# A change to a kernel

A Trainium2 kernel in raw Bass. Each change is traced through the code before it is run; then its result is given, and at the end why.

## The inputs

From the reference program:

~~~python
kernel_name = 'mk_audio_tower_d1_tok_audfeat1024_r4_6f4d16'
~~~

The reference program's inputs, by name, type and shape:

~~~text
x: float32 [8, 750, 256]
L0_tok_conv_w: float32 [256, 256, 2]
L0_tok_conv_b: float32 [256]
L0_tok_ln_gamma: float32 [256]
L0_tok_ln_beta: float32 [256]
L0_attn_Wq: float32 [1024, 256]
L0_attn_Wk: float32 [256, 256]
L0_attn_Wv: float32 [256, 256]
L0_attn_Wo: float32 [256, 1024]
L0_ffn_wg1: float32 [256, 64]
L0_ffn_bg1: float32 [64]
L0_ffn_wg2: float32 [64, 8]
L0_ffn_w_in: float32 [8, 256, 512]
L0_ffn_w_out: float32 [8, 512, 256]
~~~

## The kernel

This version passes the check below. Parts that the changes do not touch are left out, as marked.

~~~python
import concourse.bass as bass
from concourse import mybir
from contextlib import ExitStack
F32 = mybir.dt.float32
F32R = mybir.dt.float32r
I32 = mybir.dt.int32
U32 = mybir.dt.uint32
ALU = mybir.AluOpType
ACT = mybir.ActivationFunctionType
AX = mybir.AxisListType
BATCHES, FRAMES, DM = 8, 750, 256
SEQ = FRAMES // 2
P = 128
TT = -(-SEQ // P)
LAST = SEQ - (TT - 1) * P
QW = SEQ + SEQ % 2
TOK = BATCHES * SEQ
HEADS, KV, HD = 16, 4, 64
PAIRS = HEADS // 2
WINDOW = 256
SOFTCAP = 30.0
SCALE = HD ** -0.5
EPS = 1e-5
EXPERTS, HID, TOPK, GATE = 8, 512, 2, 64
CAP = TOK + P
ROW = DM + 2
FT = (TOK * TOPK + EXPERTS * (P - 1)) // P
NOWHERE = EXPERTS * CAP
OFF = 1 << 20
UNROLL = 6
HALVES = (slice(0, HID // 2), slice(HID // 2, HID))
LISTED = BATCHES - 2
FIRST = 24
REST = FT - FIRST
EW = 4 * 2 * HID
DURING = 4
# ... lines 37 to 40 left out
REG = W0 + W2
assert REG == 2 * W1 and REG <= 512
LAG = 2
NP_ = 4
LATE_PAIRS = {1: PAIRS - 2, 4: PAIRS - 1}
LOWER, UPPER = slice(0, 64), slice(64, 128)
NR = 4
SR = 8
SW = QW // SR
assert QW % SR == 0
AT_TRANSPOSES, AT_HIDDEN, AT_LOGITS, AT_SLOTS = 2, 4, 5, 7
SPLITS = [(e, half) for e in range(EXPERTS) for half in range(2)]
SPLIT_FROM = 4
EARLY_Q = 6
QKV = ["k0", "k1"] + [f"q{j}" for j in range(EARLY_Q)] + ["v0", "v1", "v2"]
LATE_QS = [f"q{j}" for j in range(EARLY_Q, PAIRS)]
WO = ["w0", "w1", "w2"]
XT = ["xt0", "xt1", "xt2"]
CV = ["cv0", "cv1", "cv2"]
X2T = ["x2t0", "x2t1"]
XNT = ["xnt0", "xnt1"]
RK = ["tri", "tot"]
def jobs_of(back, front, attention=True):
    out = list(QKV) if attention else []
    out += XT if front else []
    out += LATE_QS if attention else []
    out += CV if front else []
    out += WO if back else []
    out += X2T + ["g", "l"] if back else []
    out += XNT if front else []
    out += RK if back else []
    return out
PER_TURN = len(jobs_of(True, True))
assert PER_TURN % 3 == 0
PROLOGUE = XT + CV + XNT
FIRST_JOB = PER_TURN - len(PROLOGUE) - len(jobs_of(False, True))
class Turn:
# ... lines 78 to 93 left out
    def bank(self, name):
        if not self.attention and self.b == BATCHES and name not in WO:
            return 2
        return (self.bank_start + self.local[name]) % 3
    def before(self, name):
        return self.base + (self.local[name] - FIRST_JOB)
    def upto(self, name):
        return self.base + (self.local[name] - FIRST_JOB + 1)
def turns(engine_loop, body):
    body(Turn(0))
    body(Turn(1))
    with engine_loop(2, BATCHES - 1) as b:
        body(Turn(b))
    body(Turn(BATCHES - 1))
def front_done(b):
    behind = 0 if isinstance(b, int) and b <= 1 else len(RK)
    return Turn(b).base - (FIRST_JOB + behind)
def recip_uses(n, p):
    per_batch = PAIRS // NR
    if isinstance(n, int):
        return n // PAIRS * per_batch + p // NR + 1
    return (n - p) // NR + (p // NR + 1)
def sent(b):
    return b * (16 * TOPK * TT)
class Link:
    def __init__(self, sem, engine):
        self.sem, self.engine, self.n = sem, engine, 0
    def __call__(self, instruction):
        instruction.then_inc(self.sem, 1)
        self.n = self.n + 1
        self.engine.wait_ge(self.sem, self.n)
def build(nc, x, conv_w, conv_b, gamma, beta, wq, wk, wv, wo, wg1, bg1, wg2, w_in, w_out, xs, ys, rs_dram, out):
    ctx = ExitStack()
    with ctx:
        def sem(name):
            return ctx.enter_context(nc.semaphore(name))
        def sb(stack, name, shape, dt=F32):
            return stack.enter_context(nc.sbuf_tensor(name, shape, dt))
        keep = ctx
# ... lines 133 to 138 left out
        wg2_sb = sb(keep, "wg2_sb", [GATE, EXPERTS])
        ident = sb(keep, "ident", [P, P])
        before_m = sb(keep, "before_m", [P, P])
        ones_m = sb(keep, "ones_m", [P, P])
        stats3 = sb(keep, "stats3", [P, TT, 6])
        mv3 = sb(keep, "mv3", [P, TT, 2])
        ve3 = sb(keep, "ve3", [P, TT])
        rstd3 = sb(keep, "rstd3", [P, TT])
        minus_half = sb(keep, "minus_half", [P, TT])
        mx = sb(keep, "mx", [P, TT, 1])
        shifted = sb(keep, "shifted", [P, TT, EXPERTS])
        expd = sb(keep, "expd", [P, TT, EXPERTS])
        denom = sb(keep, "denom", [P, TT, 1])
        rdenom = sb(keep, "rdenom", [P, TT, 1])
        probs = sb(keep, "probs", [P, TT, EXPERTS])
        top8 = sb(keep, "top8", [P, TT, 8])
        idx8 = sb(keep, "idx8", [P, TT, 8], U32)
        idxf = sb(keep, "idxf", [P, TT, TOPK])
        iota8 = sb(keep, "iota8", [P, TT, EXPERTS])
        hot0 = sb(keep, "hot0", [P, TT, EXPERTS])
        hot1 = sb(keep, "hot1", [P, TT, EXPERTS])
        hots = sb(keep, "hots", [P, TT, EXPERTS])
        chosen = sb(keep, "chosen", [P, TT, EXPERTS])
        valid8 = sb(keep, "valid8", [P, TT, EXPERTS])
        beyond = sb(keep, "beyond", [P, TT, TOPK])
        carry = sb(keep, "carry", [P, TT + 1, EXPERTS])
        carry0 = sb(keep, "carry0", [P, EXPERTS])
        rank = sb(keep, "rank", [P, TT, EXPERTS])
        pick0 = sb(keep, "pick0", [P, TT, EXPERTS])
        pick1 = sb(keep, "pick1", [P, TT, EXPERTS])
        slotf = sb(keep, "slotf", [P, TT, TOPK])
        slotg = sb(keep, "slotg", [P, TT, TOPK])
        slot = sb(keep, "slot", [P, TT, TOPK], I32)
        place = sb(keep, "place", [P, TT, TOPK])
        padi = sb(keep, "padi", [1, EXPERTS], I32)
        cntf = sb(keep, "cntf", [P, EXPERTS])
        cnti = sb(keep, "cnti", [P, EXPERTS], I32)
        cnts = sb(keep, "cnts", [P, EXPERTS], I32)
        tilesf = sb(keep, "tilesf", [P, EXPERTS])
        starts = sb(keep, "starts", [P, EXPERTS])
        done = sb(keep, "done", [P, EXPERTS])
        onward = sb(keep, "onward", [P, EXPERTS])
        ends = sb(keep, "ends", [P, EXPERTS])
        lag_rows = sb(keep, "lag_rows", [P, EXPERTS])
        iota_j = sb(keep, "iota_j", [1, FT])
        tile_j = sb(keep, "tile_j", [1, FT])
        total1 = sb(keep, "total1", [1, 1])
        over = sb(keep, "over", [1, FT, EXPERTS])
        expf = sb(keep, "expf", [1, FT])
        rowf = sb(keep, "rowf", [1, FT])
        rowg = sb(keep, "rowg", [1, FT])
        past = sb(keep, "past", [1, FT])
        rowh = sb(keep, "rowh", [1, FT])
        table = sb(keep, "table", [1, 2, FT], I32)
        pad_rows = sb(keep, "pad_rows", [P, ROW])
        tick_dve = sb(keep, "tick_dve", [1, 1])
# ... lines 195 to 256 left out
        ps = ctx.enter_context(nc.psum_tensor("ps", [P, 8, 512], F32))
        S_BANK, O_BANK, G_BANK = 0, 3, 5
# ... lines 259 to 267 left out
        drained = sem("drained")
# ... lines 269 to 303 left out
        exp_lo = sem("exp_lo")
# ... lines 305 to 321 left out
        def general(turn, name, width=512):
            at = 256 if not turn.attention and name == RK[1] else 0
            return ps[:, G_BANK + turn.bank(name), at:min(at + width, 512)]
        def h_tile(b, t):
            return h_all[:, bass.ds((b * TT + t) * DM, DM)]
        def h_batch(b):
            return h_all[:, bass.ds(b * (TT * DM), TT * DM)].rearrange("p (t d) -> p t d", t=TT)
        def weight(e, half, low):
            return ew[:, e * EW + (2 * half + low) * 2 * HID:e * EW + (2 * half + low + 1) * 2 * HID]
        def load_expert(engine, e, half):
            engine.dma_start(weight(e, half, 1).bitcast(F32).rearrange("p (c o) -> p c o", c=2 + 2 * half),
                             (w_in, w_out)[half][e, :, :].rearrange("(c p) o -> p c o", p=P)
                             ).then_inc(raw_in[e][half], 16)
        stage = prob[:, :, :].rearrange("p n c -> p (n c)")
        ST_CONV, ST_Q = 0, 4 * DM
        ST_KV = ST_Q + 2 * HEADS * HD
        @block.sync
        def _(sp):
            def load_x(b):
                sp.dma_start(x_sb[:, 0:TT - 1, :],
                             x[bass.ds(b, 1), 0:(TT - 1) * P, :].rearrange("a (t p) f -> p (a t) f", p=P)
                             ).then_inc(x_in, 16)
                sp.dma_start(x_sb[0:LAST, TT - 1, :],
                             x[bass.ds(b, 1), (TT - 1) * P:SEQ, :].rearrange("a p f -> p (a f)")).then_inc(x_in, 16)
            sp.wait_ge(consts, 1)
            load_x(0)
# ... lines 348 to 359 left out
            def next_x(b):
                sp.wait_ge(drained, Turn(b - 2).upto(XT[-1]))
                sp.wait_ge(x_summed, b)
                load_x(b)
# ... lines 364 to 366 left out
            def spread_sums(n, slot):
                sp.wait_ge(raised[0], n + 1)
                sp.dma_start(sums[0:SR, slot, :], ring[64:65, slot, 0, :]).then_inc(sums_in[slot], 16)
                sp.wait_ge(raised[1], n + 1)
                sp.dma_start(sums[SR:2 * SR, slot, :], ring[0:1, slot, 1, :]).then_inc(sums_in[slot], 16)
            def write_recip(n, p):
                sp.wait_ge(rsums_ready, n + 1)
                sp.dma_start(rs_dram[p % NR, :, :].rearrange("s (r c) -> (s r) c", r=SR),
                             rsums[:, p % NR, :]).then_inc(rsums_out[p % NR], 16)
            def spread_recip(n, p):
                slot = p % NR
                sp.wait_ge(rsums_out[slot], recip_uses(n, p) * 16)
                for half in range(2):
                    sp.dma_start(recip[64 * half:64 * half + 64, slot, :],
                                 rs_dram[slot, half, :].partition_broadcast(64)).then_inc(recip_in[slot], 16)
# ... lines 382 to 407 left out
            def load_rows(j, u, reuse):
                row = sp.value_load(table[0:1, 1, bass.ds(j, 1)], min_val=0, max_val=NOWHERE)
                if reuse is not None:
                    sp.wait_ge(y_out[u], reuse)
                sp.dma_start(xt_rows[:, u, :], xs[bass.ds(row, P), :]).then_inc(rows_in[u], 16)
            def load_six(i):
                for u in range(UNROLL):
                    load_rows(i * UNROLL + u, u, i * 16)
# ... lines 416 to 420 left out
            for half in range(2):
                load_expert(sp, 6, half)
            sp.wait_ge(filled, Turn(BATCHES).upto("w2"))
            for half in range(2):
                load_expert(sp, 7, half)
# ... lines 426 to 428 left out
            for e in range(EXPERTS):
                row = sp.value_load(padi[0:1, e:e + 1], min_val=0, max_val=NOWHERE - P)
                sp.dma_start(xs[bass.ds(row, P), :], pad_rows[:, :]).then_inc(pad_done, 16)
            sp.wait_ge(table_ready, 2)
            sp.wait_ge(pad_done, 16 * (EXPERTS + 1))
# ... lines 434 to 446 left out
        def _(pool):
            g = nc.gpsimd
            link = Link(pool_link, pool)
            def tick(before):
                pool.wait_ge(ticked, before + 1)
                g.tensor_tensor(tick_pool[:, :], eps_c[0:1, 0:1], eps_c[0:1, 0:1], ALU.add).then_inc(ticked, 1)
            g.memset(x_sb[:, TT - 1, :], 0.0).then_inc(consts, 1)
            g.memset(tick_pool[:, :], 0.0).then_inc(ticked, 1)
# ... lines 455 to 493 left out
            def rstd(which, mv, ve, r, count):
                pool.wait_ge(var_ready[which], count)
                link(g.tensor_tensor(ve[:, :], mv[:, :, 1], eps_c[:, :], ALU.add))
                g.tensor_tensor(r[:, :], ve[:, :], minus_half[:, :], ALU.pow).then_inc(rstd_ready[which], 1)
            def front_sum(b):
                pool.wait_ge(x_in, 32 * (b + 1))
                if not isinstance(b, int) or b > 0:
                    pool.wait_ge(z_ready, b)
                g.tensor_tensor(xsum[:, :, :], x_sb[:, :, 0:DM], x_sb[:, :, DM:2 * DM], ALU.add
                                ).then_inc(x_summed, 1)
                pool.wait_ge(x_summed, b + 1)
                g.tensor_tensor(xsum[:, :, :], xsum[:, :, :],
                                bias2[:, :].unsqueeze(1).to_broadcast([P, TT, DM]),
                                ALU.add).then_inc(xsum_ready, 1)
            def front_affine(b):
                pool.wait_ge(z_ready, b + 1)
                link(g.tensor_tensor(xsum[:, :, :], y_sb[:, :, :],
                                     gamma_b[:, :].unsqueeze(1).to_broadcast([P, TT, DM]), ALU.mult))
                g.tensor_tensor(h_batch(b), xsum[:, :, :],
                                beta_b[:, :].unsqueeze(1).to_broadcast([P, TT, DM]),
                                ALU.add).then_inc(h1_ready, 1)
            def front(b):
                rstd(0, mv1, ve1, rstd1, b + 1)
                front_affine(b)
                rstd(1, mv2, ve2, rstd2, b + 1)
            def dispatch(b, tiles=0):
                pool.wait_ge(slots_ready, b + 1)
                pool.wait_ge(copy_ready, b + 1)
                tick(b + tiles)
                for t in range(TT):
                    for k in range(TOPK):
                        g.indirect_dma_start(
                            out=xs, out_offset=bass.IndirectOffsetOnAxis(ap=slot[:, t, k:k + 1], axis=0),
                            in_=payload[:, k, t, :], in_offset=None,
                            bounds_check=EXPERTS * CAP - 1, oob_is_err=False).then_inc(scattered, 16)
            def divide(n, p):
                slot = p % NR
                pool.wait_ge(recip_in[slot], recip_uses(n, p) * 32)
                for half in range(2):
                    rows = slice(64 * half, 64 * half + 64)
                    last = g.tensor_tensor(ot[rows, p, :], ring[rows, slot, half, :], recip[rows, slot, :], ALU.mult)
                last.then_inc(normed, 1)
# ... lines 536 to 540 left out
            def late_divides(b, all_rows_end):
                all_rows_end()
                for p in (PAIRS - 2, PAIRS - 1):
                    divide(b * PAIRS + p, p)
                pool.wait_ge(normed, (b + 1) * PAIRS)
            def turn(tn):
# ... lines 547 to 550 left out
                if tn.back:
                    late_divides(b - 1, lambda: pool.wait_ge(xsum_ready, b + 2) if tn.front else None)
                if not isinstance(b, int) or b > 1:
                    dispatch(b - 2)
# ... lines 555 to 580 left out
            def scatter(j_done, u):
                pool.wait_ge(fy_done, j_done)
                last_dispatched = not isinstance(j_done, int) or j_done > AT_SLOTS + 1
                tick(j_done + (BATCHES - 1 if last_dispatched else BATCHES - 2))
                g.indirect_dma_start(
                    out=ys.rearrange("t (k d) -> (t k) d", k=TOPK),
                    out_offset=bass.IndirectOffsetOnAxis(ap=xt_rows[:, u, DM:DM + 1].bitcast(I32), axis=0),
                    in_=y_rows[:, u, :], in_offset=None,
                    bounds_check=TOPK * TOK - 1, oob_is_err=False).then_inc(y_out[u], 16)
# ... lines 590 to 597 left out
        def _(act):
            s = nc.scalar
            F = ACT.Copy
# ... lines 601 to 603 left out
            s.activation(cwh[:, :, :].rearrange("p c o -> p (c o)"), stage[:, ST_CONV:ST_Q], F
                         ).then_inc(split_hi, 1)
            def hi(tn, name, dst, width, src=None):
                act.wait_ge(filled, tn.upto(name))
                s.activation(dst, general(tn, name, width) if src is None else src, F).then_inc(hi_done, 1)
            def xt_hi(tn):
                for t in range(TT):
                    hi(tn, XT[t], xth[:, t, :], 512)
            def xnt_hi(tn):
                for c in range(2):
                    hi(tn, XNT[c], xnh[:, c, :], TT * P)
# ... lines 615 to 620 left out
            def raise_a(n, p):
                act.wait_ge(pv_done, 2 * n + 1)
                if not isinstance(n, int) or n >= NR:
                    act.wait_ge(normed, n - (NR - 1))
                s.activation(ring[:, p % NR, 0, :], ps[:, O_BANK, 0:QW], F).then_inc(raised[0], 1)
            def q_hi(tn, j):
                act.wait_ge(filled, tn.upto(f"q{j}"))
                src = general(tn, f"q{j}", QW)
                s.activation(qs[LOWER, 0, j, :], src[LOWER, :], F)
                s.activation(qs[UPPER, 1, j, :], src[UPPER, :], F).then_inc(hi_done, 1)
            def turn(tn):
                b = tn.b
                for c in range(2):
                    act.wait_ge(filled, tn.upto(f"k{c}"))
                    src = general(tn, f"k{c}", TT * P)
                    for own, other, g in ((LOWER, UPPER, 2 * c), (UPPER, LOWER, 2 * c + 1)):
# ... lines 637 to 644 left out
                for p in range(PAIRS):
# ... lines 646 to 671 left out
                    if isinstance(b, int) and b == BATCHES - 1 and LAG <= p < LAG + DURING:
                        if p == LAG:
                            act.wait_ge(filled, tn.upto(LATE_QS[-1]))
                            act.wait_ge(h1_ready, BATCHES)
                        for half in range(2):
# ... lines 677 to 679 left out
            def copy_rows(b):
                act.wait_ge(xn2_ready, b + 1)
                s.activation(payload[:, 1, :, 0:DM], payload[:, 0, :, 0:DM], F).then_inc(copy_ready, 1)
            def gate(tn):
                act.wait_ge(filled, tn.upto("g"))
                s.activation(gate_t[:, :], general(tn, "g", TT * P)[0:GATE, :], ACT.Gelu,
                             bias=bg1_sb[:, 0:1]).then_inc(gate_ready, 1)
            def router_exp(b):
                act.wait_ge(shift_ready, b + 1)
                s.activation(expd[:, :, :], shifted[:, :, :], ACT.Exp).then_inc(expd_ready, 1)
            def expert_hi(e, half):
                act.wait_ge(raw_in[e][half], 16)
                s.activation(weight(e, half, 0), weight(e, half, 1).bitcast(F32), F).then_inc(exp_hi, 1)
# ... lines 693 to 698 left out
            def beside(j):
                if j == AT_TRANSPOSES:
                    copy_rows(BATCHES - 1)
                if j == AT_HIDDEN:
                    gate(last)
                if j == AT_LOGITS + 1:
                    router_exp(BATCHES - 1)
            def fx_high(n, u):
                act.wait_ge(fx_filled, n + 1)
                s.activation(fxh[:, u % 2, :], ps[:, u % 2, 0:2 * P], F).then_inc(fx_hi, 1)
            def gelu(n, u):
                act.wait_ge(fh_filled, n + 1)
                s.activation(act_h[:, u % 2, :], ps[:, 2 + u % 2, :], ACT.Gelu).then_inc(gelued, 1)
            def ft_high(n, u):
                for half, cols in enumerate(HALVES):
                    act.wait_ge(ft_filled, n * 2 + (half + 1))
                    s.activation(fhh[:, u % 2, cols], ps[:, 4 + half, 0:HID // 2], F).then_inc(ft_hi, 1)
            def six(base, more):
                for u in range(UNROLL):
                    j = base + u
                    if isinstance(j, int):
                        beside(j)
                    ft_high(j, u)
                    if more or u + 1 < UNROLL:
                        gelu(j + 1, u + 1)
                    if more or u + 2 < UNROLL:
                        fx_high(j + 2, u + 2)
# ... lines 726 to 741 left out
        def _(dve):
            v = nc.vector
            link = Link(dve_link, dve)
            def tick():
                return v.memset(tick_dve[:, :], 0.0)
            def split_low(dst_lo, src, hi_ap, count):
                dve.wait_ge(split_hi, count)
                v.tensor_tensor(dst_lo, src, hi_ap.bitcast(F32), ALU.subtract).then_inc(split_lo, 1)
            split_low(cwl[:, :, :].rearrange("p c o -> p (c o)"), stage[:, ST_CONV:ST_Q],
                      cwh[:, :, :].rearrange("p c o -> p (c o)"), 1)
            def lo(tn, name, dst, hi_ap, width, nth):
                dve.wait_ge(hi_done, nth)
                v.tensor_tensor(dst, general(tn, name, width), hi_ap.bitcast(F32),
                                ALU.subtract).then_inc(drained, 1)
            def hi_count(b, k):
                return b * 15 + (5 + k)
            def xt_lo(tn, first):
                for t in range(TT):
                    lo(tn, XT[t], xtl[:, t, :], xth[:, t, :], 512, first + t + 1)
            def xnt_lo(tn, first):
                for c in range(2):
                    lo(tn, XNT[c], xnl[:, c, :], xnh[:, c, :], TT * P, first + c + 1)
            def moments(src, mv, which, st):
                tick()
                for t in range(TT):
                    last = v.bn_stats(st[:, t, :], src(t))
                link(last)
                tick()
                for t in range(TT):
                    last = v.bn_aggr(mv[:, t, :], st[:, t, :])
                last.then_inc(var_ready[which], 1)
            def conv_add(tn, b):
                dve.wait_ge(xsum_ready, b + 1)
                for t in range(TT):
                    dve.wait_ge(filled, tn.upto(CV[t]))
                    v.scalar_tensor_tensor(y_sb[:, t, :], xsum[:, t, :], 0.5, general(tn, CV[t], DM),
                                           ALU.mult, ALU.add).then_inc(drained, 1)
                dve.wait_ge(drained, tn.upto(CV[TT - 1]))
                moments(lambda t: y_sb[:, t, :], mv1, 0, stats)
            def norm(dst, src, mv, r, which, count, done):
                dve.wait_ge(rstd_ready[which], count)
                for t in range(TT):
                    last = v.tensor_scalar(dst(t), src(t), mv[:, t, 0:1], r[:, t:t + 1], ALU.subtract, ALU.mult)
                last.then_inc(done, 1)
            def front_norm(b):
                norm(lambda t: y_sb[:, t, :], lambda t: y_sb[:, t, :], mv1, rstd1, 0, b + 1, z_ready)
            def front_moments(b):
                dve.wait_ge(h1_ready, b + 1)
                moments(lambda t: h_tile(b, t), mv2, 1, stats)
            def front_xn(b):
                norm(lambda t: xn[:, t, :], lambda t: h_tile(b, t), mv2, rstd2, 1, b + 1, xn_ready)
            def residual(tn, b):
                for t in range(TT):
                    dve.wait_ge(filled, tn.upto(WO[t]))
                    v.tensor_tensor(h_tile(b, t), general(tn, WO[t], DM), h_tile(b, t), ALU.add
                                    ).then_inc(drained, 1)
                dve.wait_ge(drained, tn.upto(WO[TT - 1]))
                moments(lambda t: h_tile(b, t), mv3, 2, stats3)
            def back_xn(b):
                if not isinstance(b, int) or b > 0:
                    dve.wait_ge(scattered, sent(b))
                norm(lambda t: payload[:, 0, t, 0:DM], lambda t: h_tile(b, t), mv3, rstd3, 2, b + 1, xn2_ready)
            def x2t_copy(tn, parts=(0, 1)):
                for c in parts:
                    dve.wait_ge(filled, tn.upto(X2T[c]))
                    v.tensor_copy(x2t[:, c, :], general(tn, X2T[c], TT * P)).then_inc(drained, 1)
            def shift(tn, b):
                dve.wait_ge(filled, tn.upto("l"))
                src = general(tn, "l", TT * EXPERTS).rearrange("p (t e) -> p t e", t=TT)
                link(v.tensor_reduce(mx[:, :, :], src, AX.X, ALU.max))
                v.tensor_tensor(shifted[:, :, :], src, mx[:, :, :].to_broadcast([P, TT, EXPERTS]),
                                ALU.subtract).then_inc(shift_ready, 1)
                dve.wait_ge(shift_ready, b + 1)
                tick().then_inc(drained, 2)
            def choose(b):
                dve.wait_ge(expd_ready, b + 1)
                link(v.tensor_reduce(denom[:, :, :], expd[:, :, :], AX.X, ALU.add))
                link(v.reciprocal(rdenom[:, :, :], denom[:, :, :]))
                link(v.tensor_tensor(probs[:, :, :], expd[:, :, :],
                                     rdenom[:, :, :].to_broadcast([P, TT, EXPERTS]), ALU.mult))
                tick()
                for t in range(TT):
                    last = v.max(top8[:, t, :], probs[:, t, :])
                link(last)
                tick()
                for t in range(TT):
                    last = v.max_index(idx8[:, t, :], top8[:, t, :], probs[:, t, :])
                link(last)
                for k in range(TOPK):
                    v.tensor_copy(payload[:, k, :, DM:DM + 1].bitcast(I32), place[:, :, k:k + 1])
                    v.tensor_copy(payload[:, k, :, DM + 1:ROW], top8[:, :, k:k + 1])
                link(v.tensor_copy(idxf[:, :, :], idx8[:, :, 0:TOPK]))
                v.tensor_tensor(hot0[:, :, :], iota8[:, :, :], idxf[:, :, 0:1].to_broadcast([P, TT, EXPERTS]),
                                ALU.is_equal)
                link(v.tensor_tensor(hot1[:, :, :], iota8[:, :, :],
                                     idxf[:, :, 1:2].to_broadcast([P, TT, EXPERTS]), ALU.is_equal))
                v.tensor_scalar(place[:, :, :], place[:, :, :], float(TOPK * SEQ), None, ALU.add)
                link(v.tensor_tensor(hots[:, :, :], hot0[:, :, :], hot1[:, :, :], ALU.add))
                v.tensor_tensor(chosen[:, :, :], hots[:, :, :], valid8[:, :, :], ALU.mult
                                ).then_inc(chosen_ready, 1)
            def slots(tn, b):
                dve.wait_ge(filled, tn.upto("tot"))
                tot = general(tn, "tot", TT * EXPERTS).rearrange("p (t e) -> p t e", t=TT)
                tri = general(tn, "tri", TT * EXPERTS).rearrange("p (t e) -> p t e", t=TT)
                for t in range(TT):
                    link(v.tensor_tensor(carry[:, t + 1, :], carry[:, t, :], tot[:, t, :], ALU.add))
                link(v.tensor_tensor(rank[:, :, :], carry[:, 0:TT, :], tri, ALU.add))
                tick().then_inc(drained, 2)
                v.tensor_tensor(pick0[:, :, :], hot0[:, :, :], rank[:, :, :], ALU.mult)
                v.tensor_copy(carry[:, 0, :], carry[:, TT, :])
                link(v.tensor_tensor(pick1[:, :, :], hot1[:, :, :], rank[:, :, :], ALU.mult))
                v.tensor_reduce(slotf[:, :, 0:1], pick0[:, :, :], AX.X, ALU.add)
                link(v.tensor_reduce(slotf[:, :, 1:2], pick1[:, :, :], AX.X, ALU.add))
                link(v.tensor_tensor(slotg[:, :, :], slotf[:, :, :], beyond[:, :, :], ALU.add))
                v.tensor_copy(slot[:, :, :], slotg[:, :, :]).then_inc(slots_ready, 1)
            def raise_b(n, p):
                dve.wait_ge(pv_done, 2 * n + 2)
                if not isinstance(n, int) or n >= NR:
                    dve.wait_ge(normed, n - (NR - 1))
                v.tensor_copy(ring[:, p % NR, 1, :], ps[:, O_BANK + 1, 0:QW]).then_inc(raised[1], 1)
            def invert(n, p):
                slot_ = p % NR
                dve.wait_ge(sums_in[slot_], recip_uses(n, p) * 32)
                v.reciprocal(rsums[:, slot_, :], sums[:, slot_, :]).then_inc(rsums_ready, 1)
            def mask(n, p):
                dve.wait_ge(exped, n + 1)
                r = prob[:, p % NP_, :]
                a = r[:, 0:2 * REG].rearrange("p (r c) -> p r c", r=2)
                v.tensor_tensor(a[:, :, 0:P], a[:, :, 0:P], causal[:, :].unsqueeze(1).to_broadcast([P, 2, P]),
                                ALU.mult)
                v.tensor_tensor(a[:, :, 2 * P:REG], a[:, :, 2 * P:REG],
                                win_causal[:, :].unsqueeze(1).to_broadcast([P, 2, 2 * W2]), ALU.mult)
                c = r[:, 2 * REG:3 * REG].rearrange("p (r c) -> p r c", r=2)
                v.tensor_tensor(c[:, :, 0:P], c[:, :, 0:P], causal[:, :].unsqueeze(1).to_broadcast([P, 2, P]),
                                ALU.mult).then_inc(masked, 1)
# ... lines 877 to 892 left out
            def q_low(tn, j, nth):
                dve.wait_ge(hi_done, hi_count(tn.b, nth))
                src = general(tn, f"q{j}", QW)
                for own, other, head in ((LOWER, UPPER, 0), (UPPER, LOWER, 1)):
                    last = v.tensor_tensor(qs[other, head, j, :], src[own, :],
                                           qs[own, head, j, :].bitcast(F32), ALU.subtract)
                last.then_inc(drained, 1)
            def qk_low(tn):
                b = tn.b
                for c in range(2):
                    dve.wait_ge(hi_done, hi_count(b, c + 1))
                    src = general(tn, f"k{c}", TT * P)
                    for own, g in ((LOWER, 2 * c), (UPPER, 2 * c + 1)):
                        last = v.tensor_tensor(kl[own, g, :], src[own, :], kh[own, g, :].bitcast(F32), ALU.subtract)
                    last.then_inc(drained, 1)
                for j in range(EARLY_Q):
                    q_low(tn, j, j + 3)
# ... lines 910 to 918 left out
            def v_copies(tn):
                for t in range(TT):
                    dve.wait_ge(filled, tn.upto(f"v{t}"))
                    src = general(tn, f"v{t}", DM).rearrange("p (g s d) -> p g s d", g=2, s=2)
                    dst = vo[:, t, :, :].rearrange("p (g s) c -> p g s c", s=2)
                    v.tensor_copy(dst[:, :, 0, 0:HD], src[:, :, 0, :])
                    v.tensor_copy(dst[:, :, 1, HD:P], src[:, :, 1, :]).then_inc(drained, 1)
            def turn(tn):
                b = tn.b
# ... lines 928 to 969 left out
            def expert_lo(e, half):
                dve.wait_ge(exp_hi, 2 * e + half + 1)
                v.tensor_tensor(weight(e, half, 1), weight(e, half, 1).bitcast(F32),
                                weight(e, half, 0).bitcast(F32), ALU.subtract).then_inc(exp_lo, 1)
            def prefix(tiles):
                link(v.tensor_copy(ends[:, 0:1], tiles[:, 0:1]))
                for e in range(1, EXPERTS):
                    link(v.tensor_tensor(ends[:, e:e + 1], ends[:, e - 1:e], tiles[:, e:e + 1], ALU.add))
            def whole_tiles(extra):
                link(v.tensor_tensor(cntf[:, :], carry[:, 0, :], carry0[:, :], ALU.subtract))
                link(v.tensor_scalar(cntf[:, :], cntf[:, :], float(extra), None, ALU.add))
                link(v.tensor_copy(cnti[:, :], cntf[:, :]))
                link(v.tensor_scalar(cnts[:, :], cnti[:, :], 7, None, ALU.logical_shift_right))
                link(v.tensor_copy(tilesf[:, :], cnts[:, :]))
                link(v.tensor_scalar(lag_rows[:, :], tilesf[:, :], float(-P), float(CAP), ALU.mult, ALU.add))
            def rows_of_tiles(n):
                link(v.tensor_tensor(over[:, 0:n, :], ends[0:1, :].unsqueeze(1).to_broadcast([1, n, EXPERTS]),
                                     tile_j[:, 0:n].unsqueeze(2).to_broadcast([1, n, EXPERTS]), ALU.is_le))
                link(v.tensor_reduce(expf[:, 0:n], over[:, 0:n, :], AX.X, ALU.add))
                link(v.tensor_tensor(over[:, 0:n, :], over[:, 0:n, :],
                                     lag_rows[0:1, :].unsqueeze(1).to_broadcast([1, n, EXPERTS]), ALU.mult))
                link(v.tensor_reduce(rowf[:, 0:n], over[:, 0:n, :], AX.X, ALU.add))
                link(v.scalar_tensor_tensor(rowg[:, 0:n], tile_j[:, 0:n], float(P), rowf[:, 0:n],
                                            ALU.mult, ALU.add))
# ... lines 994 to 1008 left out
            def pad_places():
                v.tensor_copy(padi[:, :], carry[0:1, 0, :]).then_inc(pad_ready, 1)
                whole_tiles(P - 1)
            def tiles_left():
                link(v.tensor_tensor(tilesf[:, :], tilesf[:, :], done[:, :], ALU.subtract))
                v.scalar_tensor_tensor(lag_rows[:, :], done[:, :], float(P), lag_rows[:, :], ALU.mult, ALU.add)
                prefix(tilesf)
                link(v.scalar_tensor_tensor(lag_rows[:, :], onward[:, :], float(P), lag_rows[:, :],
                                            ALU.mult, ALU.add))
                link(v.tensor_scalar(total1[:, :], ends[0:1, EXPERTS - 1:EXPERTS], -1.0, None, ALU.add))
            def second_table():
                v.tensor_scalar(past[:, 0:REST], iota_j[:, 0:REST], total1[:, 0:1], None, ALU.is_gt)
                link(v.tensor_scalar(tile_j[:, 0:REST], iota_j[:, 0:REST], total1[:, 0:1], None, ALU.min))
                rows_of_tiles(REST)
                v.tensor_copy(table[:, 0, FIRST:FT], expf[:, 0:REST])
            def second_rows():
                link(v.tensor_scalar(rowf[:, 0:1], done[0:1, 0:1], float(P), None, ALU.mult))
                link(v.tensor_scalar(rowg[:, 0:REST], rowg[:, 0:REST], rowf[:, 0:1], None, ALU.add))
                link(v.scalar_tensor_tensor(rowh[:, 0:REST], past[:, 0:REST], float(NOWHERE), rowg[:, 0:REST],
                                            ALU.mult, ALU.add))
                link(v.tensor_scalar(rowh[:, 0:REST], rowh[:, 0:REST], float(NOWHERE), None, ALU.min))
                v.tensor_copy(table[:, 1, FIRST:FT], rowh[:, 0:REST]).then_inc(table_ready, 1)
            turn(Turn(0))
            before = link.n
# ... lines 1033 to 1052 left out
            def beside(j):
                if j in (AT_TRANSPOSES + 1, AT_TRANSPOSES + 2):
                    x2t_copy(last_turn, (j - AT_TRANSPOSES - 1,))
                if j == AT_LOGITS:
                    shift(last_turn, BATCHES - 1)
                if j == AT_LOGITS + 1:
                    choose(BATCHES - 1)
                if j == AT_SLOTS:
                    slots(last_turn, BATCHES - 1)
            def beside_late(j):
                for step, part in enumerate((pad_places, tiles_left, second_table, second_rows)):
                    if j == AT_SLOTS + step:
                        part()
            def fx_low(n, u):
                dve.wait_ge(fx_hi, n + 1)
                v.tensor_tensor(fxl[:, u % 2, :], ps[:, u % 2, 0:2 * P], fxh[:, u % 2, :].bitcast(F32),
                                ALU.subtract).then_inc(fx_lo, 1)
            def ft_low(n, u):
                for half, cols in enumerate(HALVES):
                    dve.wait_ge(ft_hi, n * 2 + (half + 1))
                    v.tensor_tensor(fhl[:, u % 2, cols], ps[:, 4 + half, 0:HID // 2], fhh[:, u % 2, cols].bitcast(F32),
                                    ALU.subtract).then_inc(ft_lo, 1)
            def gated(n, u, reuse):
                if reuse is not None:
                    dve.wait_ge(y_out[u], reuse)
                dve.wait_ge(fy_filled, n + 1)
                v.tensor_scalar(y_rows[:, u, :], ps[:, 6, 0:DM], xt_rows[:, u % UNROLL, DM + 1:ROW],
                                None, ALU.mult).then_inc(fy_done, 1)
            def six(i, base, head, more):
                for u in range(UNROLL):
                    j = base + u
                    if isinstance(j, int):
                        beside(j)
                    ft_low(j, u)
                    if more or u + 2 < UNROLL:
                        fx_low(j + 2, u + 2)
                    if isinstance(j, int):
                        beside_late(j)
                    gated(j, u, None if head else i * 16)
# ... lines 1092 to 1101 left out
            for b in range(BATCHES):
                dve.wait_ge(fin_loaded[b], 32)
                o = fin_in[:, b, :, 0:DM]
                link(v.tensor_tensor(o, o, fin_in[:, b, :, DM:2 * DM], ALU.add))
                v.tensor_tensor(o, o, h_batch(b), ALU.add).then_inc(fin_ready, 1)
        @block.tensor
        def _(pe):
            t_ = nc.tensor
            def claim(tn, name):
                n = tn.before(name)
                if isinstance(n, int) and not tn.attention and tn.b == BATCHES and name not in WO:
                    if name not in ("l", "tot"):
                        pe.wait_ge(drained, n)
                    return
                if not isinstance(n, int):
                    pe.wait_ge(drained, n - 2)
                elif n >= 3:
                    pe.wait_ge(drained, n - 2)
            def three(out_ap, terms):
                steps = [(a, c) for ah, al, ch, cl in terms for a, c in ((ah, ch), (ah, cl), (al, ch))]
                for i, (a, c) in enumerate(steps):
                    last = t_.matmul(out_ap, a, c, start=(i == 0), stop=(i == len(steps) - 1))
                return last
            def transposes(tn):
                for t in range(TT):
                    claim(tn, XT[t])
                    dst = general(tn, XT[t])
                    for c in range(4):
                        last = t_.transpose(dst[:, c * P:(c + 1) * P], x_sb[:, t, c * P:(c + 1) * P], ident[:, :])
                    last.then_inc(filled, 1)
            def conv(tn):
                for t in range(TT):
                    claim(tn, CV[t])
                    if t == 0:
                        pe.wait_ge(drained, tn.upto(XT[TT - 1]))
                    three(general(tn, CV[t], DM),
                          [(xth[:, t, c * P:(c + 1) * P], xtl[:, t, c * P:(c + 1) * P], cwh[:, c, :], cwl[:, c, :])
                           for c in range(4)]).then_inc(filled, 1)
            def xn_transposes(tn, b):
                pe.wait_ge(xn_ready, b + 1)
                for c in range(2):
                    claim(tn, XNT[c])
                    dst = general(tn, XNT[c], TT * P)
                    for t in range(TT):
                        last = t_.transpose(dst[:, t * P:(t + 1) * P], xn[:, t, c * P:(c + 1) * P], ident[:, :])
                    last.then_inc(filled, 1)
            def project_query(tn, j):
                claim(tn, f"q{j}")
                three(general(tn, f"q{j}", QW),
                      [(wqh[:, c, j * P:(j + 1) * P], wql[:, c, j * P:(j + 1) * P],
                        xnh[:, c, 0:QW], xnl[:, c, 0:QW]) for c in range(2)]).then_inc(filled, 1)
            def project(tn):
                b = tn.b
                pe.wait_ge(drained, front_done(b))
                for j in range(2):
                    claim(tn, f"k{j}")
# ... lines 1158 to 1165 left out
            def project_values(tn):
                for t in range(TT):
                    claim(tn, f"v{t}")
                    cols = slice(t * P, (t + 1) * P)
                    three(general(tn, f"v{t}", DM),
                          [(xnh[:, c, cols], xnl[:, c, cols], wkvh[:, 1, c, :], wkvl[:, 1, c, :])
                           for c in range(2)]).then_inc(filled, 1)
            def score(n, j):
                if not isinstance(n, int) or n >= 1:
                    pe.wait_ge(capped, n)
                for half in range(2):
                    g = 2 * (j // 4) + half
                    region = ps[:, S_BANK + half, :]
                    for kt, dst in ((0, region[:, 0:W0]), (2, region[:, W0:REG]),
                                    (1, ps[:, S_BANK + 2, half * W1:(half + 1) * W1])):
                        cols = slice(kt * P, (kt + 1) * P)
                        t_.matmul(dst, kh[:, g, cols], qs[:, half, j, kt * P:QW], start=True, stop=False)
                        last = t_.matmul(dst, kl[:, g, cols], qs[:, half, j, kt * P:QW], start=False, stop=True)
                last.then_inc(scores, 1)
# ... lines 1185 to 1198 left out
            def output(tn, b):
                pe.wait_ge(normed, (b + 1) * PAIRS)
                for t in range(TT):
                    claim(tn, WO[t])
                    rows = P if t < TT - 1 else QW - t * P
                    for c in range(PAIRS):
                        last = t_.matmul(general(tn, WO[t], DM)[0:rows, :], ot[:, c, t * P:t * P + rows],
                                         wo_sb[:, c, :], start=(c == 0), stop=(c == PAIRS - 1))
                    last.then_inc(filled, 1)
            def last_output(tn):
                for pairs in ((0, 1, 2, 3), (4, 5), (6, 7)):
                    pe.wait_ge(normed, (BATCHES - 1) * PAIRS + (pairs[-1] + 1))
                    for t in range(TT):
                        if pairs[0] == 0:
                            claim(tn, WO[t])
                        rows = P if t < TT - 1 else QW - t * P
                        for c in pairs:
                            last = t_.matmul(general(tn, WO[t], DM)[0:rows, :], ot[:, c, t * P:t * P + rows],
                                             wo_sb[:, c, :], start=(c == 0), stop=(c == PAIRS - 1))
                        if pairs[-1] == PAIRS - 1:
                            last.then_inc(filled, 1)
            def x2_transposes(tn, b, parts=(0, 1)):
                pe.wait_ge(xn2_ready, b + 1)
                for c in parts:
                    claim(tn, X2T[c])
                    dst = general(tn, X2T[c], TT * P)
                    for t in range(TT):
                        last = t_.transpose(dst[:, t * P:(t + 1) * P], payload[:, 0, t, c * P:(c + 1) * P],
                                            ident[:, :])
                    last.then_inc(filled, 1)
            def router_hidden(tn, b):
                claim(tn, "g")
                pe.wait_ge(drained, tn.upto(X2T[1]))
                for c in range(2):
                    last = t_.matmul(general(tn, "g", TT * P)[0:GATE, :], wg1_sb[:, c, :], x2t[:, c, :],
                                     start=(c == 0), stop=(c == 1))
                last.then_inc(filled, 1)
            def router_logits(tn, b):
                claim(tn, "l")
                pe.wait_ge(gate_ready, b + 1)
                for t in range(TT):
                    last = t_.matmul(general(tn, "l")[:, t * EXPERTS:(t + 1) * EXPERTS],
                                     gate_t[:, t * P:(t + 1) * P], wg2_sb[:, :], start=True, stop=True)
                last.then_inc(filled, 1)
            def counts(tn, b):
                pe.wait_ge(chosen_ready, b + 1)
                for name, m in (("tri", before_m), ("tot", ones_m)):
                    claim(tn, name)
                    t_.matmul(general(tn, name, TT * EXPERTS), m[:, :],
                              chosen[:, :, :].rearrange("p t e -> p (t e)"), start=True, stop=True
                              ).then_inc(filled, 1)
# ... lines 1250 to 1258 left out
            def turn(tn):
                b = tn.b
                project(tn)
                for p in range(PAIRS):
                    n = b * PAIRS + p
                    pe.wait_ge(drained, tn.upto(f"q{p}"))
                    score(n, p)
                    if p == 0:
# ... lines 1267 to 1272 left out
                    if p == LAG:
                        pe.wait_ge(drained, tn.upto("v2"))
                    if p >= LAG:
                        values(n - LAG, p - LAG)
# ... lines 1277 to 1279 left out
                        if tn.front:
                            conv(tn)
                    if p == 2 and tn.back:
                        pe.wait_ge(weights_in[2], 64)
                        output(tn, b - 1)
                    if p == 4 and tn.back:
                        x2_transposes(tn, b - 1)
                    if p == 5 and tn.back:
                        router_logits(tn, b - 1)
                    if p == 6 and tn.front:
                        xn_transposes(tn, b + 1)
                    if p == 7 and tn.back:
                        counts(tn, b - 1)
            turns(pe.Fori, turn)
            last_turn = Turn(BATCHES)
            for pair in (PAIRS - 2, PAIRS - 1):
                values((BATCHES - 1) * PAIRS + pair, pair)
            last_output(last_turn)
            def row_transposes(n, u, i):
                pe.wait_ge(rows_in[u % UNROLL], (i + 1) * 16)
                if not isinstance(n, int) or n >= 2:
                    pe.wait_ge(fx_lo, n - 1)
                for c in range(2):
                    last = t_.transpose(ps[:, u % 2, c * P:(c + 1) * P],
                                        xt_rows[:, u % UNROLL, c * P:(c + 1) * P], ident[:, :])
                last.then_inc(fx_filled, 1)
            def up(n, u, e):
                pe.wait_ge(fx_lo, n + 1)
                if not isinstance(n, int) or n >= 2:
                    pe.wait_ge(gelued, n - 1)
                three(ps[:, 2 + u % 2, :],
                      [(fxh[:, u % 2, c * P:(c + 1) * P], fxl[:, u % 2, c * P:(c + 1) * P],
                        ew[:, bass.ds(e * EW + c * HID, HID)], ew[:, bass.ds(e * EW + (2 + c) * HID, HID)])
                       for c in range(2)]).then_inc(fh_filled, 1)
            def h_transposes(n, u):
                pe.wait_ge(gelued, n + 1)
                for half in range(2):
                    if not isinstance(n, int) or n >= 1:
                        pe.wait_ge(ft_lo, n * 2 + (half - 1))
                    for c in (2 * half, 2 * half + 1):
                        last = t_.transpose(ps[:, 4 + half, c % 2 * P:(c % 2 + 1) * P],
                                            act_h[:, u % 2, c * P:(c + 1) * P], ident[:, :])
                    last.then_inc(ft_filled, 1)
            def down(n, u, e):
                if not isinstance(n, int) or n >= 1:
                    pe.wait_ge(fy_done, n)
                dst = ps[:, 6, 0:DM]
                for half in range(2):
                    pe.wait_ge(ft_lo, n * 2 + (half + 1))
                    for c in (2 * half, 2 * half + 1):
                        cols = slice(c * P, (c + 1) * P)
                        high = ew[:, bass.ds(e * EW + 4 * HID + c * DM, DM)]
                        low = ew[:, bass.ds(e * EW + 6 * HID + c * DM, DM)]
                        t_.matmul(dst, fhh[:, u % 2, cols], high, start=(c == 0), stop=False)
                        t_.matmul(dst, fhh[:, u % 2, cols], low, start=False, stop=False)
                        last = t_.matmul(dst, fhl[:, u % 2, cols], high, start=False, stop=(c == 3))
                last.then_inc(fy_filled, 1)
            def expert_of(j):
                e = pe.value_load(table[0:1, 0, bass.ds(j, 1)], min_val=0, max_val=EXPERTS - 1)
                pe.wait_ge(exp_lo, e * 2 + 2)
                return e
            def beside(j):
                if j in (AT_TRANSPOSES, AT_TRANSPOSES + 1):
                    x2_transposes(last_turn, BATCHES - 1, (j - AT_TRANSPOSES,))
                if j == AT_HIDDEN:
                    router_hidden(last_turn, BATCHES - 1)
                if j == AT_LOGITS:
                    router_logits(last_turn, BATCHES - 1)
                if j == AT_SLOTS:
                    counts(last_turn, BATCHES - 1)
            def six(i, base, more):
                e = expert_of(base)
                for u in range(UNROLL):
                    j = base + u
                    if isinstance(j, int):
                        beside(j)
                    h_transposes(j, u)
                    if more or u + 1 < UNROLL:
                        after = expert_of(j + 1)
                        up(j + 1, u + 1, after)
                    if more or u + 2 < UNROLL:
                        row_transposes(j + 2, u + 2, i if u + 2 < UNROLL else i + 1)
                    down(j, u, e)
                    e = after
            pe.wait_ge(table_ready, 1)
            row_transposes(0, 0, 0)
            row_transposes(1, 1, 0)
            up(0, 0, expert_of(0))
            pe.wait_ge(drained, last_turn.upto("w2"))
            six(0, 0, True)
            six(1, UNROLL, True)
            pe.wait_ge(table_ready, 2)
            with pe.Fori(2, FT // UNROLL - 1) as i:
                six(i, i * UNROLL, True)
            six(FT // UNROLL - 1, FT - UNROLL, False)
LINKS = 19
def kernel(x, L0_tok_conv_w, L0_tok_conv_b, L0_tok_ln_gamma, L0_tok_ln_beta, L0_attn_Wq, L0_attn_Wk, L0_attn_Wv,
           L0_attn_Wo, L0_ffn_wg1, L0_ffn_bg1, L0_ffn_wg2, L0_ffn_w_in, L0_ffn_w_out):
    import numpy as np
    import concourse.bacc as bacc
    from concourse.bass_utils import run_bass_kernel_spmd
    def paired(w):
        w = np.asarray(w).reshape(2, 2, HEADS // KV, HD, -1)
        return w.transpose(0, 2, 1, 3, 4).reshape(HEADS * HD, -1)
    arrays = {
        "x": np.asarray(x).reshape(BATCHES, SEQ, 2 * DM),
        "conv_w": np.asarray(L0_tok_conv_w).transpose(2, 1, 0).reshape(2 * DM, DM),
        "conv_b": np.asarray(L0_tok_conv_b),
        "gamma": np.asarray(L0_tok_ln_gamma),
        "beta": np.asarray(L0_tok_ln_beta),
        "wq": paired(L0_attn_Wq).T,
# ... lines 1391 to 1401 left out
    args = [nc.dram_tensor(n, a.shape, mybir.dt.from_np(a.dtype), kind="ExternalInput").ap()
            for n, a in arrays.items()]
    xs = nc.dram_tensor("expert_rows", (NOWHERE + P, ROW), F32).ap()
    ys = nc.dram_tensor("gated_rows", (TOK, TOPK * DM), F32).ap()
    out = nc.dram_tensor("out", (BATCHES, SEQ, DM), F32, kind="ExternalOutput").ap()
    rs_dram = nc.dram_tensor("sum_reciprocals", (NR, 2, QW), F32).ap()
    build(nc, *args, xs, ys, rs_dram, out)
    result = run_bass_kernel_spmd(nc, [arrays], core_ids=[0])
    return result.results[0]["out"]
~~~

## The check

Each version is built for the chip and then run in the instruction-level simulator with its race detector on. The run must end, and the outputs must be finite and agree with the reference within bounds. A version can fail by a data race, a semaphore race, a deadlock, NaN or inf, wrong values, a read of memory that it has not written, or a refusal by the build. The simulator fills memory that was never written with NaN and refuses most reads of bytes that still belong to an earlier tile.

## Change 1, to the kernel above

~~~diff
--- before.py
+++ after.py
@@ -163,6 +163,7 @@
         beyond = sb(keep, "beyond", [P, TT, TOPK])
         carry = sb(keep, "carry", [P, TT + 1, EXPERTS])
         carry0 = sb(keep, "carry0", [P, EXPERTS])
+        in_tile = sb(keep, "in_tile", [P, TT, EXPERTS])
         rank = sb(keep, "rank", [P, TT, EXPERTS])
         pick0 = sb(keep, "pick0", [P, TT, EXPERTS])
         pick1 = sb(keep, "pick1", [P, TT, EXPERTS])
@@ -843,10 +844,12 @@
                 dve.wait_ge(filled, tn.upto("tot"))
                 tot = general(tn, "tot", TT * EXPERTS).rearrange("p (t e) -> p t e", t=TT)
                 tri = general(tn, "tri", TT * EXPERTS).rearrange("p (t e) -> p t e", t=TT)
-                for t in range(TT):
-                    link(v.tensor_tensor(carry[:, t + 1, :], carry[:, t, :], tot[:, t, :], ALU.add))
-                link(v.tensor_tensor(rank[:, :, :], carry[:, 0:TT, :], tri, ALU.add))
-                tick().then_inc(drained, 2)
+                v.tensor_copy(rank[:, :, :], tri).then_inc(drained, 1)
+                v.tensor_copy(in_tile[:, :, :], tot).then_inc(drained, 1)
+                dve.wait_ge(drained, tn.upto("tot"))
+                for t in range(TT):
+                    link(v.tensor_tensor(carry[:, t + 1, :], carry[:, t, :], in_tile[:, t, :], ALU.add))
+                link(v.tensor_tensor(rank[:, :, :], carry[:, 0:TT, :], rank[:, :, :], ALU.add))
                 v.tensor_tensor(pick0[:, :, :], hot0[:, :, :], rank[:, :, :], ALU.mult)
                 v.tensor_copy(carry[:, 0, :], carry[:, TT, :])
                 link(v.tensor_tensor(pick1[:, :, :], hot1[:, :, :], rank[:, :, :], ALU.mult))
@@ -1304,6 +1307,7 @@
                                         xt_rows[:, u % UNROLL, c * P:(c + 1) * P], ident[:, :])
                 last.then_inc(fx_filled, 1)
             def up(n, u, e):
+                pe.wait_ge(exp_lo, e * 2 + 2)
                 pe.wait_ge(fx_lo, n + 1)
                 if not isinstance(n, int) or n >= 2:
                     pe.wait_ge(gelued, n - 1)
@@ -1335,9 +1339,7 @@
                         last = t_.matmul(dst, fhl[:, u % 2, cols], high, start=False, stop=(c == 3))
                 last.then_inc(fy_filled, 1)
             def expert_of(j):
-                e = pe.value_load(table[0:1, 0, bass.ds(j, 1)], min_val=0, max_val=EXPERTS - 1)
-                pe.wait_ge(exp_lo, e * 2 + 2)
-                return e
+                return pe.value_load(table[0:1, 0, bass.ds(j, 1)], min_val=0, max_val=EXPERTS - 1)
             def beside(j):
                 if j in (AT_TRANSPOSES, AT_TRANSPOSES + 1):
                     x2_transposes(last_turn, BATCHES - 1, (j - AT_TRANSPOSES,))
@@ -1348,19 +1350,19 @@
                 if j == AT_SLOTS:
                     counts(last_turn, BATCHES - 1)
             def six(i, base, more):
-                e = expert_of(base)
+                e, after = expert_of(base), expert_of(base + 1)
                 for u in range(UNROLL):
                     j = base + u
                     if isinstance(j, int):
                         beside(j)
                     h_transposes(j, u)
                     if more or u + 1 < UNROLL:
-                        after = expert_of(j + 1)
                         up(j + 1, u + 1, after)
                     if more or u + 2 < UNROLL:
                         row_transposes(j + 2, u + 2, i if u + 2 < UNROLL else i + 1)
+                        later = expert_of(j + 2) if u + 1 < UNROLL else None
                     down(j, u, e)
-                    e = after
+                    e, after = after, later
             pe.wait_ge(table_ready, 1)
             row_transposes(0, 0, 0)
             row_transposes(1, 1, 0)
~~~

### Trace

1. Diff, in order:
   - Allocation: adds `in_tile` `[P, TT, EXPERTS]`, fp32, 3*8*4 = 96 bytes per partition.
   - `slots`: `tri` is copied to `rank` and `tot` to `in_tile`, each adding 1 to `drained`. A wait for `tn.upto("tot")` follows. The carry chain reads `in_tile`, `rank` is added in place, and the `tick` with +2 goes.
   - `up`: gains `pe.wait_ge(exp_lo, e * 2 + 2)`.
   - `expert_of`: loses that wait and only loads from `table`.
   - `six` on PE: loads `e` and `after` at the top and `later` after each `row_transposes`, then rotates the three.

2. Space and operands. SBUF grows by 96 bytes; the total cannot be formed because allocations are left out. Both new copies read fp32 PSUM and write fp32 SBUF on the Vector engine, with one PSUM input each. The carry and rank adds now have both inputs in SBUF, all from partition 0, so no two inputs start in different quadrants. The in-place add uses the same pattern for input and output.

3. Does the new wait on `drained` reach its value? `tri` and `tot` are the last two jobs of a turn, and `tn.upto("tot")` is `tn.before("tri") + 2`. The two copies supply 2, so everything earlier must have been counted already.
   - Turn 8, no attention: `residual` gives 3, `x2t_copy` gives 2 over j = 3 and 4, `shift` gives 2 at j = 5 for `g` and `l`, and `slots` at j = 7 gives 2. That is 9 for the nine jobs w0..w2, x2t0, x2t1, g, l, tri, tot. The wait is met exactly.
   - Middle turn: the DVE `turn` body is left out. PE's claim of `tot` waits for `before("tot") - 2`, which covers xnt0. `xnt_lo` drains xnt0 and xnt1 in one loop, and `slots` starts only after `filled` reaches `upto("tot")`. Had `slots` preceded `xnt_lo`, that claim could not have been met by genuine drains. The count before the copies is therefore `before("tri")`.
   - Turn 7, no front: `tot`'s claim needs everything through g, and `shift` adds g and l together. `choose` must precede `chosen_ready`, which PE needs before `counts`.
   
   All printed increments of `drained` are on DVE, so two ordered increments by the waiting engine meet the wait.

4. Can the earlier release of `tri` let PE overwrite live data? Take a middle turn with `tri` as job m and `tot` as m+1. The next turn's k0 is m+2, uses the bank of m-1, and needs `drained >= m`. k1 is m+3, uses `tri`'s bank, and needs m+1, reached when the copy of `tri` completes. q0 is m+4, uses `tot`'s bank, and needs m+2, reached after the copy of `tot`. After the first increment PE may write `tri`'s bank while DVE reads `tot`'s, and these are different banks. In turn 8 both lie in bank 7, at columns 0 and 256. DVE reads only once `filled` covers both, and no later claim names that bank. Each increment sits on the reading instruction itself, and by the Trainium skill's PSUM page an update attached to an engine instruction fires on its completion.

5. Does `rank` or `in_tile` get read before its write lands? The Trainium skill's VectorE page warns that the pipeline drain does not make a same-engine read after write safe. Here `dve.wait_ge(drained, tn.upto("tot"))` stands between the copies and every reader, and it needs both increments. Each carry step is linked: t = 0 writes `carry[:, 1]`, t = 1 reads it after the link, and t = 2 writes `carry[:, 3]`. The rank add is linked, so `pick0` and `pick1` need nothing from the removed tick.

6. Writes over old data. Last batch's `pick0` and `pick1` read `rank`; `link(pick1)` waits for the later of the two, long before the new copy of `tri`. The copy into `carry[:, 0, :]` precedes `pick1` in the strict FIFO and is behind the same link. `in_tile`'s readers are all linked. Nothing is open.

7. Is the link total disturbed? The old sequence had 3 carry links and 1 rank link, and so has the new one. A full turn has 3 from `moments`, 1 from `shift`, 8 from `choose` and 7 from `slots`: 19, equal to `LINKS`. Its use is left out, but the number still agrees.

8. `six` on PE, first trip, base 0: `e` = E0, `after` = E1.
   - u=0: `up(1)` with E1, `later` = E2, `down(0)` with E0; the pair becomes E1, E2.
   - u=1: `up(2)` with E2, `later` = E3, `down(1)` with E1.
   - u=4: `up(5)` with E5, `later` = E6, `down(4)` with E4; the pair becomes E5, E6.
   - u=5: `up(6)` with E6, `later` = None, `down(5)` with E5.
   
   The None is not used, since the next call reloads both. A middle trip in the `Fori`, i = 2, base 12, loads entries 12 to 18 in the same pattern.

9. Last trip, `more` false, with positions relative to base: u=3 runs `up(4)` with E4, sets `later` = E5, and the pair becomes E4, E5. u=4 runs `up(5)` with E5 and skips the block, leaving `later` at E5; after `down(4)` the pair becomes E5, E5. u=5 makes no `up` and `down(5)` takes E5. The stale value is harmless, and no load passes the end of the table.

10. Does the look-ahead read unwritten table entries? `six(0)` loads up to 6 and `six(1)` up to 12, both under `table_ready >= 1`. `first_table` is left out; the old code loaded the same maximum of 12 there. `second_table` writes from `FIRST` = 24, disjoint from these, and the `Fori` stands after `table_ready >= 2`.

11. Which reads lost the `exp_lo` wait? `up(n)` waits itself, at the point where the old `expert_of(j + 1)` waited. `down(j)` reads the weights of the expert used by `up(j)`, issued earlier on PE behind that expert's wait; for base entries it was the previous six's last `up`, or `up(0, 0, ...)`. The removed wait at the top of `six` repeated one already met. `row_transposes`, `h_transposes` and `beside` read no expert weights. No wait moves earlier past something it depends on, so no cycle forms.

12. Registers: three expert values can be live instead of two, with the same seven loads per full six. Nothing printed suggests a refusal.

13. Weighing: no fault was found. The riskiest new access is the in-place add reading `rank` just after its copy from PSUM, closed by `dve.wait_ge(drained, tn.upto("tot"))`; its count rests on step 3. The weights read by `down` are closed by the wait now inside `up`. The expectation is a pass, with small residual risk from the unseen `turn` body and register allocation.

Verdict before the run: it passes the check (chance of passing: 90 in 100).

### Result

The version passed the check.

## Why change 1 passed

A near version failed with a data race:

~~~text
PsumBankConflict: PSUM bank conflict (core 0): PE WRITE(ps) and the earlier DVE READ(ps) both use PSUM bank 6, partitions 0-31, and nothing orders them: the earlier instruction is DVE instruction #259 and engine PE is only synchronized with DVE instructions through #258.
Prior Instruction I-2764 : DVE TensorCopy out=[dt.float32@rank_set:[[24, 128], [1, 24]]] in=[dt.float32@ps_set+3072:[[4096, 128], [1, 24]]]  update:S[drained]++1
[cut]
~~~

From that version to this one:

~~~diff
--- before.py
+++ after.py
@@ -845,6 +845,6 @@
                 tot = general(tn, "tot", TT * EXPERTS).rearrange("p (t e) -> p t e", t=TT)
                 tri = general(tn, "tri", TT * EXPERTS).rearrange("p (t e) -> p t e", t=TT)
+                v.tensor_copy(rank[:, :, :], tri).then_inc(drained, 1)
                 v.tensor_copy(in_tile[:, :, :], tot).then_inc(drained, 1)
-                v.tensor_copy(rank[:, :, :], tri).then_inc(drained, 1)
                 dve.wait_ge(drained, tn.upto("tot"))
                 for t in range(TT):
~~~

The easiest place to break is the early release of `tri`'s bank. PE counts releases: `claim` waits for `drained` to reach `n - 2`, and `general` rotates three banks. If `tri` is job m and `tot` is m+1, k1 of the next turn is m+3. It lands in `tri`'s bank and waits only for m+1. The first of the two new increments must therefore belong to the read of `tri`.

Here it does: `v.tensor_copy(rank[:, :, :], tri).then_inc(drained, 1)` stands first. The copy of `tot` gives m+2, which q0, the next user of `tot`'s bank, waits for.

The near version copied `tot` first, so m+1 was reached while `tri` was still unread. Its message fits: the DVE read writes `rank_set` from `ps_set+3072`, and 3072 / 512 is bank 6. PE was synchronized only through DVE #258, likely the `tot` copy, while #259 read the bank. The PE writer is cut from the message, so k1 is likely.

The old code added 2 on one `tick` after the linked adds had read both banks, so order could not matter. The counting rule comes from the code and the conflict from the message. The Trainium skill's PSUM page likewise lists a TensorE write against a VectorE read of one bank and quadrant as a collision.

On a chip. No chip run of this version is shown, and a pass in the simulator leaves that open.

The trace in hindsight. The forecast was right. Step 4 decided it: "k1 is m+3, uses `tri`'s bank, and needs m+1, reached when the copy of `tri` completes" is the exact relation that the near version broke. 

Step 13 named the in-place add on `rank` as the riskiest access; the near version shows that the order of the two increments was at least as delicate, though step 4 had closed it. The run settles the doubts of steps 3 and 12 for the build and simulator: `drained` reaches `tn.upto("tot")`, and three live expert values are accepted. Step 3 rested partly on the left-out DVE `turn`, step 7 on the unseen use of `LINKS`, and step 10 on `first_table`.

To carry over. When one combined semaphore increment is split into one per PSUM bank, check that the increments occur in the order in which the other engine's counted claims reuse the banks, since a count says how many reads ended and not which.
